# A change to a kernel

A Trainium2 kernel in raw Bass. Each change is traced through the code before it is run; then its result is given, and at the end why.

## The inputs

From the reference program:

~~~python
kernel_name = 'mk_decoder_preln_d2_seqx_r8_54b733'
~~~

The reference program's inputs, by name, type and shape:

~~~text
x: float32 [64, 64, 128]
ctx_1024: float32 [64, 64, 128]
mask_1x1xSxS2_bk0: bool [1, 1, 64, 64]
L0_attn_w_dw: float32 [128, 3]
L0_attn_w_pw: float32 [128, 128]
L0_attn_w_qkv: float32 [384, 128]
L0_attn_w_o: float32 [128, 128]
L0_attn_w_gate: float32 [128, 128]
L0_attn_b_gate: float32 [128]
L0_attn_ln_g: float32 [128]
L0_attn_ln_b: float32 [128]
L0_attn_w_moe_gate: float32 [4, 128]
L0_attn_w1: float32 [4, 512, 128]
L0_attn_b1: float32 [4, 512]
L0_attn_w2: float32 [4, 128, 512]
L0_attn_b2: float32 [4, 128]
L0_xattn_g1: float32 [128]
L0_xattn_b1: float32 [128]
L0_xattn_g2: float32 [128]
L0_xattn_b2: float32 [128]
L0_xattn_Wq: float32 [128, 1024]
L0_xattn_Wkv: float32 [128, 2048]
L0_xattn_Wout: float32 [1024, 128]
L0_ffn_router_w: float32 [8, 128]
L0_ffn_rg: float32 [8, 128, 512]
L0_ffn_ru: float32 [8, 128, 512]
L0_ffn_rd: float32 [8, 512, 128]
L0_ffn_sg: float32 [128, 1024]
L0_ffn_su: float32 [128, 1024]
L0_ffn_sd: float32 [1024, 128]
L1_attn_Wq: float32 [128, 128]
L1_attn_bq: float32 [128]
L1_attn_Wk: float32 [128, 128]
L1_attn_bk: float32 [128]
L1_attn_Wv: float32 [128, 128]
L1_attn_bv: float32 [128]
L1_attn_Wo: float32 [128, 128]
L1_attn_bo: float32 [128]
L1_xattn_Wq: float32 [128, 1024]
L1_xattn_Wk: float32 [128, 1024]
L1_xattn_Wv: float32 [128, 1024]
L1_xattn_Wo: float32 [1024, 128]
L1_xattn_rel_bias: float32 [16, 32]
L1_ffn_router_w: float32 [8, 128]
L1_ffn_router_b: float32 [8]
L1_ffn_expert_w: float32 [8, 128, 128]
L1_ffn_expert_b: float32 [8, 128]
~~~

## The kernel

This version passes the check below. Parts that the changes do not touch are left out, as marked.

~~~python
from contextlib import ExitStack
import concourse.bass as bass
from concourse import mybir
import numpy as np
F32 = mybir.dt.float32
U32 = mybir.dt.uint32
U8 = mybir.dt.uint8
ALU = mybir.AluOpType
ACT = mybir.ActivationFunctionType
AX = mybir.AxisListType
P = 128
D = 128
SEQ = 64
# ... lines 14 to 19 left out
N = GT * P
H = 16
HP = H // 2
DH0 = D // H
DHX = 64
# ... lines 25 to 45 left out
def over(ap, axis, count):
    shape = list(ap.shape)
    return ap.unsqueeze(axis).broadcast_to(shape[:axis] + [count] + shape[axis:])
# ... lines 49 to 57 left out
        self.stats = sem(name + "_stats")
        self.var = sem(name + "_var")
        self.rstd = sem(name + "_rstd")
        self.normed = sem(name + "_normed")
def step_of(g, d):
    return g, d
def count(step, per, extra):
    g, d = step
    return per * g + (per * d + extra)
def reach(engine, sem, value):
    if not isinstance(value, int) or value > 0:
        engine.wait_ge(sem, value)
def run_steps(engine, steps, body, depth=2, lead=1):
# ... lines 71 to 79 left out
def is_first(step):
    return isinstance(step[0], int) and step[1] == 0
def later(step, n):
    return step_of(step[0], step[1] + n)
def norm_stats(dve, m, step, src, sem, count_of_norms, before, tiles=2):
    total = tiles * count_of_norms
# ... lines 86 to 93 left out
def norm_root(pool, m, step, sem, count_of_norms, before, tiles=2):
    pool.wait_ge(sem.var, count(step, count_of_norms, before + 1))
    pool.tensor_tensor(m.rstd[:, 0:tiles], m.var_eps[:, 0:tiles], m.minus_half[:, 0:tiles], ALU.pow).then_inc(sem.rstd, 1)
def norm_apply(dve, m, step, src, dst, sem, count_of_norms, before, tiles=2):
# ... lines 98 to 104 left out
    l.NORMS = 3
    l.FOLDS = 4
    def sb(name, shape):
        return ctx.enter_context(nc.sbuf_tensor("xa_" + name, shape, F32))
    def sem(name):
        return stage_semaphore(nc, m, "xa_" + name)
    l.cn = sb("cn", [P, 2, D])
    l.xn = sb("xn", [P, 2, D])
    l.lat = sb("lat", [P, 2, D])
    l.kvT = sb("kvT", [P, 2, l.SB, 2 * SEQ])
    l.ln = NormSemaphores(sem, "ln")
# ... lines 116 to 142 left out
    NS = 2 * P
# ... lines 144 to 160 left out
        def sb(name, shape):
            return ctx.enter_context(nc.sbuf_tensor("la_" + name, shape, F32))
        def sem(name):
            return stage_semaphore(nc, m, "la_" + name)
        xn = sb("xn", [P, GT, D])
# ... lines 166 to 181 left out
        attnT = sb("attnT", [P, N])
# ... lines 183 to 187 left out
        top = sb("top", [P, GT])
# ... lines 189 to 197 left out
        ln = NormSemaphores(sem, "ln")
# ... lines 199 to 212 left out
        exp_ready = sem("exp_ready")
# ... lines 214 to 218 left out
        inverse_ready = sem("inverse_ready")
        kpar_ready = sem("kpar_ready")
        qpairs_ready = sem("qpairs_ready")
        scores_done = sem("scores_done")
        scores_ready = sem("scores_ready")
        num_done = sem("num_done")
        attn_ready = sem("attn_ready")
        gate_done = sem("gate_done")
        gate_ready = sem("gate_ready")
        out_done = sem("out_done")
# ... lines 229 to 684 left out
    STEPS = TILES // 2
    SB = 2 * P // SEQ
    NS = 2 * P
    KEYS = 2 * SEQ
    UNITS = 8
    UP = HP // 2
    PROJ = HP
    NORMS = 3
    LEAD = 2
    LAG = 2
    with ExitStack() as ctx:
        def sb(name, shape):
            return ctx.enter_context(nc.sbuf_tensor("xa_" + name, shape, F32))
        def sem(name):
            return stage_semaphore(nc, m, "xa_" + name)
        qk_fold, vo_fold = latent.qk_fold, latent.vo_fold
        cn, xn, lat, kvT = latent.cn, latent.xn, latent.lat, latent.kvT
# ... lines 702 to 704 left out
        qT = sb("qT", [P, 2, SB, H, SEQ])
        probs = sb("probs", [P, 4, UP, KEYS])
        probsT = sb("probsT", [P, 2, UP * P])
        top = sb("top", [P, 4, UP])
        total = sb("total", [P, 4, UP])
        attnT = sb("attnT", [P, 2, H, P])
        bank = m.bank
        TURN_BANK, ATTN_BANK, OUT_BANK, PROJ_BANK, IN_BANK = 2, 3, 4, 5, 7
        ln, kv_turned, kvT_ready = latent.ln, latent.kv_turned, latent.kvT_ready
# ... lines 714 to 716 left out
        proj_done = sem("proj_done")
        q_ready = sem("q_ready")
        scores_done = sem("scores_done")
        top_ready = sem("top_ready")
        less_top = sem("less_top")
        exp_ready = sem("exp_ready")
        sum_ready = sem("sum_ready")
        inverse_ready = sem("inverse_ready")
        probs_ready = sem("probs_ready")
        probs_turned = sem("probs_turned")
        probsT_ready = sem("probsT_ready")
        attn_done = sem("attn_done")
        attn_ready = sem("attn_ready")
        out_done = sem("out_done")
        x_added = sem("x_added")
# ... lines 732 to 736 left out
        def exists(step):
            return not isinstance(step[0], int) or step[0] + step[1] >= 0
        def unit(u):
            n = u % UNITS
            return n // 2, n % 2
# ... lines 742 to 774 left out
                def turn(step, u):
                    reach(pe, probs_ready, count(step, UNITS, u + 1))
                    reach(pe, probsT_ready, count(step, UNITS, u))
                    for n in range(UP):
                        mm = pe.transpose(bank(TURN_BANK)[:, P * n:P * n + P], probs[:, u % 4, n, :], w["ident"][:])
                    mm.then_inc(probs_turned, 1)
# ... lines 781 to 834 left out
                def copy(step, k, n):
                    act.wait_ge(proj_done, count(step, PROJ, n + 1))
                    act.activation(qT[:, k, :, 2 * n:2 * n + 2, :].rearrange("p s a q -> p a s q"),
                                   bank(PROJ_BANK + n % 2).rearrange("p (a s q) -> p a s q", a=2, q=SEQ), ACT.Copy)\
                        .then_inc(q_ready, 1)
# ... lines 840 to 964 left out
    UNITS = FS * GROUPS
# ... lines 966 to 969 left out
        def sb(name, shape, dtype=F32):
            return ctx.enter_context(nc.sbuf_tensor("rt_" + name, shape, dtype))
        def sem(name):
            return stage_semaphore(nc, m, "rt_" + name)
# ... lines 974 to 978 left out
        top = sb("top", [P, T])
        ranked = sb("ranked", [P, 2, T])
        pair_sum = sb("pair_sum", [P, T])
        first = sb("first", [P, T])
        equal = sb("equal", [P, E1, T])
        chosen = sb("chosen", [P, 2, E1, T])
        mask = sb("mask", [P, E1, T])
        summed = sb("summed", [P, E1, T])
# ... lines 987 to 994 left out
        bank = m.bank
# ... lines 996 to 999 left out
        ln = NormSemaphores(sem, "ln")
# ... lines 1001 to 1009 left out
        exp_ready = sem("exp_ready")
# ... lines 1011 to 1277 left out
def run_experts(nc, m):
    HALF = CAP // 2
    UNITS = 2 * FR
    PARTS = 3
    w = m.w
    with ExitStack() as ctx:
        def sb(name, shape):
            return ctx.enter_context(nc.sbuf_tensor("ex_" + name, shape, F32))
        def sem(name):
            return stage_semaphore(nc, m, "ex_" + name)
# ... lines 1288 to 1294 left out
        bank = m.bank
# ... lines 1296 to 1311 left out
        with nc.Block(no_gpsimd_drain=True) as block:
# ... lines 1313 to 1321 left out
            def _(pe):
# ... lines 1323 to 1335 left out
                def body(e, k, ahead):
# ... lines 1337 to 1339 left out
                    for n in range(UNITS):
                        half, f = n // FR, n % FR
# ... lines 1342 to 1398 left out
            def _(dve):
                def body(e, k, ahead):
                    if ahead < 0:
                        return
                    for n in range(UNITS):
                        half, f = n // FR, n % FR
# ... lines 1405 to 1408 left out
def slot_tiles(rows, e):
    return rows.rearrange("(e c p) d -> e p c d", c=CT, p=P)[bass.ds(e, 1)].rearrange("e p c d -> p (e c) d")
def biased_buffers(nc, m, ctx):
    b = Shared()
    INNER_TILES = 2
    def sb(name, shape, dtype=F32):
# ... lines 1415 to 1421 stand in the diff
    b.qT = [sb("qT_even", [P, H, P])]
    b.kT = [sb("kT_even", [P, H, P])]
    b.v = [sb("v_even", [P, INNER_TILES, INNER])]
    b.ln = NormSemaphores(sem, "ln")
    b.bias_ready = sem("bias_ready")
    b.in_turned = sem("in_turned")
    b.in_ready = sem("in_ready")
    b.proj_done = sem("proj_done")
    b.proj_even = sem("proj_even")
    b.proj_odd = sem("proj_odd")
    b.proj_banks = (6, 2)
    return b
def causal_attention(nc, m, biased):
    w = m.w
    STEPS = TILES // 2
    NS = 2 * P
    SB = NS // SEQ
    UNITS = 2
# ... lines 1440 to 1442 left out
    J = H // 4
# ... lines 1444 to 1447 left out
    with ExitStack() as ctx:
        def sb(name, shape):
            return ctx.enter_context(nc.sbuf_tensor("ca_" + name, shape, F32))
        def sem(name):
            return stage_semaphore(nc, m, "ca_" + name)
# ... lines 1453 to 1455 left out
        xn = sb("xn", [P, 2, D])
# ... lines 1457 to 1462 left out
        probs = sb("probs", [P, 2, 2 * HP, SEQ])
        probsT = sb("probsT", [P, 2, 2, J, P])
        top = sb("top", [P, 2, 2 * HP])
        rden = sb("rden", [P, NS])
        attnT = sb("attnT", [P, NS])
        mask_bits = ctx.enter_context(nc.sbuf_tensor("ca_mask_bits", [P, SEQ], U8))
        mask = sb("mask", [P, SEQ])
        hidden = sb("hidden", [P, SEQ])
        bank = m.bank
        TURN_BANK, ATTN_BANK, QK_BANK, ROW_BANK = 4, 5, 6, 7
        ln = NormSemaphores(sem, "ln")
# ... lines 1474 to 1490 left out
        scores_done = sem("scores_done")
        top_ready = sem("top_ready")
        less_top = sem("less_top")
        exp_ready = sem("exp_ready")
        probs_turned = sem("probs_turned")
        probsT_ready = sem("probsT_ready")
        attn_done = sem("attn_done")
        inverse_ready = sem("inverse_ready")
        attn_ready = sem("attn_ready")
        out_done = sem("out_done")
        x_added = sem("x_added")
        loaded_mask = sem("loaded_mask")
        bias_step = sem("bias_step")
# ... lines 1504 to 1521 left out
        with nc.Block() as block:
# ... lines 1523 to 1762 left out
                def exp(step, u):
                    act.wait_ge(less_top, count(step, UNITS, u + 1))
                    act.activation(probs[:, u], probs[:, u], ACT.Exp, scale=float(DH0) ** -0.5).then_inc(exp_ready, 1)
# ... lines 1766 to 1819 left out
            def _(pool):
# ... lines 1821 to 1847 left out
                for step in range(4, STEPS):
                    pool.wait_ge(ln.normed, 2 * step)
# ... lines 1850 to 1854 left out
            def _(dve):
# ... lines 1856 to 1861 left out
                def next_normed(first):
                    reach(dve, biased.in_turned, first)
                    norm_apply(dve, m, step_of(0, first), next_tile(first), lambda t: biased.xn[:, t, :], biased.ln, 1, 0, NEXT_NORMS)
                def copy_next_q(n):
                    dve.wait_ge(biased.proj_done, n + 1)
                    dve.tensor_copy(next_q(n), next_q_bank(n)).then_inc(biased.proj_odd, 1 if n < 2 else 5)
                def scale_mask():
                    dve.wait_ge(loaded_mask, 32)
# ... lines 1870 to 1881 stand in the diff
                    norm_stats(dve, m, step, row(step), ln, 1, 0)
                def normed(step):
                    reach(dve, hT_turned, count(step, 1, 0))
                    norm_apply(dve, m, step, row(step), lambda t: xn[:, t, :], ln, 1, 0)
                def softmax(step, u):
                    def by_quarter(ap):
                        return ap.rearrange("p (g n) k -> p g n k", g=QUARTERS)
                    scores = m.ps[:, 0:QUARTERS, 0:NS].rearrange("p g (n k) -> p g n k", k=SEQ)
                    dve.wait_ge(scores_done, count(step, UNITS, u + 1))
                    dve.tensor_reduce(top[:, u].rearrange("p (g n) -> p g n", g=QUARTERS), scores, AX.X, ALU.max).then_inc(top_ready, 1)
                    reach(dve, probs_turned, count(step, 2 * UNITS, 2 * u - 2))
                    dve.wait_ge(top_ready, count(step, UNITS, u + 1))
                    dve.tensor_tensor(by_quarter(probs[:, u]), scores, by_quarter(over(top[:, u], 2, SEQ)), ALU.subtract)\
                        .then_inc(less_top, 1)
                def normalise(step, k):
                    dve.wait_ge(attn_done, count(step, UNITS, UNITS))
                    dve.reciprocal(rden[:], bank(ATTN_BANK)[:, NS:]).then_inc(inverse_ready, 1)
                    dve.wait_ge(inverse_ready, count(step, 1, 1))
                    dve.tensor_tensor(attnT[:], bank(ATTN_BANK)[:, 0:NS], rden[:], ALU.mult).then_inc(attn_ready, 1)
                def add(step):
                    dve.wait_ge(out_done, count(step, 1, 1))
                    out = m.X[:, bass.ds(count(step, 2, 0), 2), :]
                    dve.tensor_tensor(out, bank(ROW_BANK)[:, 0:NS].rearrange("p (t n) -> p t n", n=P), out, ALU.add)\
                        .then_inc(x_added, 1)
                def body(step, k, ahead):
                    here, before = ahead >= 0, has(step, 1)
# ... lines 1908 to 1944 left out
                for first in range(2):
                    stats(step_of(0, first))
                    normed(step_of(0, first))
                run_steps(dve, STEPS, body, DEPTH, LEAD)
                dve.wait_ge(x_added, STEPS)
def biased_attention(nc, m, b, route):
    w = m.w
    STEPS = TILES // 2
    NS = 2 * P
# ... lines 1954 to 1961 stand in the diff
    with ExitStack() as ctx:
        def sb(name, shape, dtype=F32):
# ... lines 1964 to 1970 stand in the diff
        kT = b.kT + [sb("kT_odd", [P, H, P])]
        v = b.v + [sb("v_odd", [P, 2, INNER])]
        probs = sb("probs", [P, 4, UH, 2, SEQ])
        probsT = sb("probsT", [P, 2, UH, P])
        top = sb("top", [P, 4, 2 * UH])
        total = sb("total", [P, 4, 2 * UH])
        attnT = sb("attnT", [P, 2, HP, P])
        bank = m.bank
        TURN_BANK, ATTN_BANK, OUT_BANK = 7, 3, 5
        ln, bias_ready, in_turned, in_ready = b.ln, b.bias_ready, b.in_turned, b.in_ready
# ... lines 1981 to 1987 stand in the diff
        exp_ready = sem("exp_ready")
        sum_ready = sem("sum_ready")
        inverse_ready = sem("inverse_ready")
        probs_ready = sem("probs_ready")
        probs_turned = sem("probs_turned")
        probsT_ready = sem("probsT_ready")
        attn_done = sem("attn_done")
        attn_ready = sem("attn_ready")
        out_done = sem("out_done")
        x_added = sem("x_added")
        top_turned = sem("top_turned")
        topT_ready = sem("topT_ready")
        topT_kept = sem("topT_kept")
# ... lines 2001 to 2022 stand in the diff
                pe.wait_ge(m.loaded_biased, 32)
                pe.wait_ge(m.loaded_top, 16)
                def turn_inputs(step):
                    pe.wait_ge(ln.normed, count(step, NORMS, NORMS))
                    pe.wait_ge(rows_ready, count(step, 1, -1))
                    copied(pe, step, -2)
                    for n, src in enumerate((xn, rows)):
                        for t in range(2):
# ... lines 2031 to 2086 stand in the diff
                        mm = pe.matmul(bank(OUT_BANK)[:, P * t:P * t + P], attnT[:, t, hp, :], w["bo1"][:, hp, :],
                                       start=(hp == 0), stop=(hp == HP - 1))
                    mm.then_inc(out_done, 1)
                def turn_top(top):
                    without_inputs = max(top[0] + top[1] + LAG + 2 - STEPS, 0)
                    pe.wait_ge(ln.normed, count(top, NORMS, NORMS * (LAG + 3) - 2) - 2 * without_inputs)
                    reach(pe, top_logits_ready, count(top, 1, 0))
                    for t in range(2):
# ... lines 2095 to 2136 stand in the diff
            def _(act):
                def inputs(step):
# ... lines 2139 to 2186 stand in the diff
                pool.wait_ge(m.loaded_ctx, 16)
                def input_rows(step):
                    reach(pool, in_turned, count(step, 1, 0))
                    pool.tensor_copy(rows[:], m.C[:, bass.ds(count(step, 2, 0), 2), :]).then_inc(rows_ready, 1)
                def keep_top(top):
                    pool.wait_ge(topT_ready, count(top, 1, 1))
# ... lines 2193 to 2230 stand in the diff
                        if isinstance(step[0], int):
                            src = step_of(0, min(max(src[0] + src[1], 0), STEPS - 1))
                        return m.X[:, bass.ds(count(src, 2, t % 2), 1), :]
                    return tile
                def stats(step):
                    top = later(step, -2 - LAG)
                    if exists(top):
                        dve.wait_ge(x_added, count(top, 1, 1))
                    norm_stats(dve, m, step, row(step), ln, 1, 0, NORMS)
                def normed(step, tiles):
# ... lines 2241 to 2326 stand in the diff
    w = m.w
    r = Shared()
    PARTS = (slice(0, TILES - GT), slice(TILES - GT, TILES))
    def sb(name, shape):
        return ctx.enter_context(nc.sbuf_tensor("te_" + name, shape, F32))
    prob = sb("prob", [P, TILES, E1])
    top = sb("top", [P, TILES])
    total = sb("total", [P, TILES])
    first = sb("first", [P, TILES])
# ... lines 2336 to 2338 left out
    r.exp_ready = stage_semaphore(nc, m, "te_exp_ready")
    r.ROUTED = 10
    def less_top(dve, part):
        at, done = PARTS[part], r.ROUTED * part
        dve.tensor_reduce(top[:, at], m.top_logits[:, at], AX.X, ALU.max).then_inc(r.routed, 1)
        dve.wait_ge(r.routed, done + 1)
        dve.tensor_tensor(prob[:, at], m.top_logits[:, at], over(top[:, at], 2, E1), ALU.subtract).then_inc(r.routed, 1)
    def exponentials(act, part):
        at = PARTS[part]
        act.wait_ge(r.routed, r.ROUTED * part + 2)
        act.activation(prob[:, at], prob[:, at], ACT.Exp).then_inc(r.exp_ready, 1)
    def choose(dve, part):
        at, done = PARTS[part], r.ROUTED * part
# ... lines 2352 to 2369 left out
    r.less_top, r.exponentials, r.choose = less_top, exponentials, choose
    return r
def top_expert(nc, m, route):
# ... lines 2373 to 2377 left out
    with ExitStack() as ctx:
        def sb(name, shape, dtype=F32):
            return ctx.enter_context(nc.sbuf_tensor("te_" + name, shape, dtype))
        def sem(name):
            return stage_semaphore(nc, m, "te_" + name)
# ... lines 2383 to 2385 left out
        summed = sb("summed", [P, 2, D])
        parts = sb("parts", [P, 2, E1, D])
        bank = m.bank
        BIAS_BANK = 6
        ln = NormSemaphores(sem, "ln")
# ... lines 2391 to 2576 left out
def decoder(nc, dram, out):
    with ExitStack() as ctx:
# ... lines 2579 to 2581 left out
        def sb(name, shape, dtype=F32):
            return ctx.enter_context(nc.sbuf_tensor(name, shape, dtype))
        def sem(name):
            return ctx.enter_context(nc.semaphore(name))
        m.X = sb("X", [P, TILES, D])
        m.C = sb("C", [P, TILES, D])
        m.ps = ctx.enter_context(nc.psum_tensor("ps", [P, 8, 512], F32))
        m.bank = lambda n: m.ps[:, n, :]
# ... lines 2590 to 2595 left out
        m.bias_values = sb("bias_values", [P, SEQ * HP])
# ... lines 2597 to 2599 left out
        m.top_logits = sb("top_logits", [P, TILES, E1])
# ... lines 2601 to 2668 left out
        route = top_route(nc, m, ctx)
# ... lines 2670 to 2782 left out
~~~

## The check

Each version is built for the chip and then run in the instruction-level simulator with its race detector on. The run must end, and the outputs must be finite and agree with the reference within bounds. A version can fail by a data race, a semaphore race, a deadlock, NaN or inf, wrong values, a read of memory that it has not written, or a refusal by the build. The simulator fills memory that was never written with NaN and refuses most reads of bytes that still belong to an earlier tile.

## Change 1, to the kernel above

~~~diff
--- before.py
+++ after.py
@@ -1415,7 +1415,6 @@
         return ctx.enter_context(nc.sbuf_tensor("ba_" + name, shape, dtype))
     def sem(name):
         return stage_semaphore(nc, m, "ba_" + name)
-    b.scaled_mask = sb("scaled_mask", [P, SEQ])
     b.bias = sb("bias", [P, HP, SEQ])
     b.xn = sb("xn", [P, 4, D])
     b.inT = sb("inT", [P, 2, 2 * P])
@@ -1870,12 +1869,11 @@
                     dve.tensor_copy(mask[:], mask_bits[:]).then_inc(bias_step, 1)
                     dve.wait_ge(bias_step, 1)
                     dve.tensor_scalar(hidden[:], mask[:], 1.0, -LOWEST, ALU.subtract, ALU.mult).then_inc(bias_step, 1)
-                    dve.tensor_scalar(biased.scaled_mask[:], mask[:], DHX ** -0.5, None, ALU.mult).then_inc(bias_step, 1)
                 def mask_bias():
                     dve.wait_ge(bias_loaded, 32)
-                    dve.tensor_tensor(biased.bias[:], m.bias_values[:].rearrange("p (h k) -> p h k", h=HP), over(mask[:], 1, HP),
-                                      ALU.mult).then_inc(bias_step, 1)
-                    dve.wait_ge(bias_step, 4)
+                    dve.scalar_tensor_tensor(out=biased.bias[:], in0=m.bias_values[:].rearrange("p (h k) -> p h k", h=HP),
+                                             scalar=DHX ** 0.5, in1=over(mask[:], 1, HP), op0=ALU.mult, op1=ALU.mult).then_inc(bias_step, 1)
+                    dve.wait_ge(bias_step, 3)
                     dve.tensor_tensor(biased.bias[:], biased.bias[:], over(hidden[:], 1, HP), ALU.add).then_inc(biased.bias_ready, 1)
                 def stats(step):
                     dve.wait_ge(combined, count(step, ADDS, ADDS))
@@ -1954,8 +1952,8 @@
     UNITS = 4
     UH = HP // 2
     PROJ = 12
+    HEADS_PROJ = 8
     COPIES = PROJ // 2
-    PER_SLOT = PROJ // UNITS
     NORMS = 4
     LEAD = 3
     LAG = 2
@@ -1964,7 +1962,7 @@
             return ctx.enter_context(nc.sbuf_tensor("ba_" + name, shape, dtype))
         def sem(name):
             return stage_semaphore(nc, m, "ba_" + name)
-        scaled_mask, bias, xn, inT = b.scaled_mask, b.bias, b.xn, b.inT
+        bias, xn, inT = b.bias, b.xn, b.inT
         topT = sb("topT", [P, 2, P])
         rows = sb("rows", [P, 2, D])
         qT = b.qT + [sb("qT_odd", [P, H, P])]
@@ -1981,7 +1979,6 @@
         proj_done, proj_even, proj_odd = b.proj_done, b.proj_even, b.proj_odd
         rows_ready = sem("rows_ready")
         scores_done = sem("scores_done")
-        masked = sem("masked")
         biased = sem("biased")
         top_ready = sem("top_ready")
         less_top = sem("less_top")
@@ -2001,22 +1998,18 @@
         keep_begun = sem("keep_begun")
         top_logits_done = sem("top_logits_done")
         top_logits_ready = sem("top_logits_ready")
-        def unit(u):
-            return u % UNITS // 2, u % 2
         def copied(engine, step, n):
             reach(engine, (proj_even, proj_odd)[n % 2], count(step, COPIES, n // 2 + 1))
         def projected(k, n):
-            if n < 8:
+            if n < HEADS_PROJ:
                 return (qT, kT)[n // 4][k][:, 4 * (n % 4):4 * (n % 4) + 4, :].rearrange("p h n -> p (h n)")
-            return v[k][:, (n - 8) // 2, N * (n % 2):N * (n % 2 + 1)]
+            return v[k][:, (n - HEADS_PROJ) // 2, N * (n % 2):N * (n % 2 + 1)]
         def proj_bank(n):
             return bank(b.proj_banks[n % 2])
         def exists(step):
             return not isinstance(step[0], int) or step[0] + step[1] >= 0
         def by_head(u):
             return probs[:, u % 4].rearrange("p h b k -> p (h b) k")
-        def softmax_late(step, ahead, s):
-            return not (s == 0 and is_first(step)) and (ahead >= 1 or ahead == 0 and s == 0)
         with nc.Block() as block:
             @block.tensor
             def _(pe):
@@ -2031,56 +2024,59 @@
                             mm = pe.transpose(proj_bank(0)[:, NS * n + P * t:NS * n + P * t + P], src[:, t, :],
                                               w["ident"][:])
                     mm.then_inc(in_turned, 1)
-                def projection(step, n):
+                def project_heads(step, n):
                     if n == 0:
                         pe.wait_ge(in_ready, count(step, 1, 1))
                     copied(pe, step, n - 2)
-                    if n < 8:
-                        tokens = inT[:, n // 4, :].rearrange("p (t b q) -> p b t q", t=2, b=2)
-                        for h in range(4):
-                            at = DHX * (4 * (n % 4) + h)
+                    tokens = inT[:, n // 4, :].rearrange("p (t b q) -> p b t q", t=2, b=2)
+                    for h in range(4):
+                        at = DHX * (4 * (n % 4) + h)
+                        for seq in range(2):
+                            mm = pe.matmul(proj_bank(n)[SEQ * seq:SEQ * seq + SEQ, P * h:P * h + P],
+                                           (w["bq"], w["bk"])[n // 4][:, at:at + DHX], tokens[:, seq], start=True, stop=True)
+                    mm.then_inc(proj_done, 1)
+                def project_values(step, n):
+                    copied(pe, step, n - 2)
+                    t = (n - HEADS_PROJ) // 2
+                    pe.matmul(proj_bank(n), inT[:, 1, P * t:P * t + P], w["bv1"][:, N * (n % 2):N * (n % 2 + 1)],
+                              start=True, stop=True).then_inc(proj_done, 1)
+                def score(step, k, t):
+                    copied(pe, step, HEADS_PROJ - 2)
+                    copied(pe, step, HEADS_PROJ - 1)
+                    reach(pe, biased, count(step, UNITS, 2 * t))
+                    at = slice(SEQ * t, SEQ * t + SEQ)
+                    for half in range(2):
+                        for n in range(UH * half, UH * half + UH):
                             for seq in range(2):
-                                mm = pe.matmul(proj_bank(n)[SEQ * seq:SEQ * seq + SEQ, P * h:P * h + P],
-                                               (w["bq"], w["bk"])[n // 4][:, at:at + DHX], tokens[:, seq], start=True, stop=True)
-                    else:
-                        t = (n - 8) // 2
-                        mm = pe.matmul(proj_bank(n), inT[:, 1, P * t:P * t + P], w["bv1"][:, N * (n % 2):N * (n % 2 + 1)],
-                                       start=True, stop=True)
-                    mm.then_inc(proj_done, 1)
-                def score(k, u):
-                    t, half = unit(u)
-                    at = slice(SEQ * t, SEQ * t + SEQ)
-                    for n in range(UH):
-                        for seq in range(2):
-                            part = slice(SEQ * seq, SEQ * seq + SEQ)
-                            for par in range(2):
-                                head = 2 * (UH * half + n) + par
-                                mm = pe.matmul(bank(seq)[SEQ * par:SEQ * par + SEQ, SEQ * n:SEQ * n + SEQ],
-                                               qT[k][part, head, at], kT[k][part, head, at], start=True, stop=True)
+                                part = slice(SEQ * seq, SEQ * seq + SEQ)
+                                for par in range(2):
+                                    mm = pe.matmul(bank(seq)[SEQ * par:SEQ * par + SEQ, SEQ * n:SEQ * n + SEQ],
+                                                   qT[k][part, 2 * n + par, at], kT[k][part, 2 * n + par, at],
+                                                   start=True, stop=True)
                     mm.then_inc(scores_done, 1)
-                def turn(step, u):
-                    reach(pe, probs_ready, count(step, UNITS, u + 1))
-                    reach(pe, probsT_ready, count(step, UNITS, u))
-                    for n in range(UH):
-                        mm = pe.transpose(bank(TURN_BANK)[:, P * n:P * n + P],
-                                          probs[:, u % 4, n].rearrange("p b k -> p (b k)"), w["ident"][:])
-                    mm.then_inc(probs_turned, 1)
-                def attend(k, u):
-                    t, half = unit(u)
-                    for n in range(UH):
+                def attend(step, k, t):
+                    copied(pe, step, PROJ - 2)
+                    copied(pe, step, PROJ - 1)
+                    pe.wait_ge(probsT_ready, count(step, UNITS, 2 * t + 2))
+                    reach(pe, attn_ready, count(step, 2, t))
+                    for n in range(HP):
                         for par in range(2):
-                            head = 2 * (UH * half + n) + par
+                            head = 2 * n + par
                             for seq in range(2):
                                 part = slice(SEQ * seq, SEQ * seq + SEQ)
                                 mm = pe.matmul(bank(ATTN_BANK + seq)[DHX * par:DHX * par + DHX, SEQ * n:SEQ * n + SEQ],
                                                v[k][part, t, DHX * head:DHX * head + DHX],
-                                               probsT[part, u % 2, n, SEQ * par:SEQ * par + SEQ], start=True, stop=True)
+                                               probsT[part, n // UH, n % UH, SEQ * par:SEQ * par + SEQ], start=True, stop=True)
                     mm.then_inc(attn_done, 1)
-                def attendable(step, u):
-                    pe.wait_ge(probsT_ready, count(step, UNITS, u + 1))
-                    reach(pe, attn_ready, count(step, UNITS, u))
+                def turn(step, u):
+                    pe.wait_ge(probs_ready, count(step, UNITS, u + 1))
+                    reach(pe, probsT_ready, count(step, UNITS, u))
+                    for n in range(UH):
+                        mm = pe.transpose(bank(TURN_BANK)[:, P * n:P * n + P],
+                                          probs[:, u, n].rearrange("p b k -> p (b k)"), w["ident"][:])
+                    mm.then_inc(probs_turned, 1)
                 def project(step, t):
-                    pe.wait_ge(attn_ready, count(step, UNITS, 2 * t + 2))
+                    pe.wait_ge(attn_ready, count(step, 2, t + 1))
                     if t == 0:
                         reach(pe, x_added, count(step, 1, 0))
                     for hp in range(HP):
@@ -2095,42 +2091,49 @@
                         mm = pe.transpose(bank(OUT_BANK)[:, NS + P * t:NS + P * t + P], xn[:, 2 + t, :], w["ident"][:])
                     mm.then_inc(top_turned, 1)
                 def top_logits(top):
-                    pe.wait_ge(topT_ready, count(top, 1, 1))
                     for t in range(2):
                         mm = pe.matmul(bank(OUT_BANK)[:, NS + E1 * t:NS + E1 * t + E1],
                                        topT[:, t, :], w["router1"][:], start=True, stop=True)
                     mm.then_inc(top_logits_done, 1)
                 def body(step, k, ahead):
                     here, before = ahead >= 0, not is_first(step)
-                    top = later(step, -LAG)
-                    for s in range(UNITS):
-                        if s == 3 and exists(top):
-                            turn_top(top)
-                        if ahead >= 1:
-                            for n in range(PER_SLOT):
-                                projection(later(step, 1), PER_SLOT * s + n)
-                        if s == 0 and ahead == 0:
-                            copied(pe, step, PROJ - 2)
-                            copied(pe, step, PROJ - 1)
-                        if ahead == 0:
-                            reach(pe, masked, count(step, UNITS, s))
-                            score(k, s)
-                        if before and s % 2:
-                            if s == 3 and exists(top):
-                                pe.wait_ge(topT_ready, count(top, 1, 1))
-                            project(later(step, -1), s // 2)
-                        if s == 3 and exists(top):
-                            top_logits(top)
-                        if here and s >= 2 or before and s < 2:
-                            turn(step, s - 2)
-                        if s == UNITS - 1 and ahead >= 2:
-                            turn_inputs(later(step, 2))
-                        if ahead >= 1:
-                            reach(pe, masked, count(step, UNITS, s))
-                            score(k, s)
-                        if here and s >= 3 or before and s < 3:
-                            attendable(step, s - 3)
-                            attend(k if s >= 3 else 1 - k, s - 3)
+                    top, last, coming = later(step, -LAG), later(step, -1), later(step, 1)
+                    if here:
+                        score(step, k, 0)
+                    if before:
+                        attend(last, 1 - k, 0)
+                    if ahead >= 1:
+                        for n in range(HEADS_PROJ):
+                            project_heads(coming, n)
+                    if before:
+                        turn(last, 2)
+                        project(last, 0)
+                        turn(last, 3)
+                    if here:
+                        score(step, k, 1)
+                    if before:
+                        attend(last, 1 - k, 1)
+                    if here:
+                        turn(step, 0)
+                    if ahead >= 1:
+                        project_values(coming, HEADS_PROJ)
+                        project_values(coming, HEADS_PROJ + 1)
+                    if here:
+                        turn(step, 1)
+                    if exists(top):
+                        turn_top(top)
+                    if ahead >= 1:
+                        project_values(coming, HEADS_PROJ + 2)
+                    if exists(top):
+                        pe.wait_ge(topT_ready, count(top, 1, 1))
+                    if before:
+                        project(last, 1)
+                    if exists(top):
+                        top_logits(top)
+                    if ahead >= 1:
+                        project_values(coming, HEADS_PROJ + 3)
+                    if ahead >= 2:
+                        turn_inputs(later(step, 2))
                 for n in range(STEPS + 1):
                     body(step_of(0, n), n % 2, min(2, STEPS - 1 - n))
             @block.scalar
@@ -2139,48 +2142,62 @@
                     act.wait_ge(in_turned, count(step, 1, 1))
                     act.activation(inT[:].rearrange("p a n -> p (a n)"), proj_bank(0), ACT.Copy).then_inc(in_ready, 1)
                 def copy(step, k, n):
-                    if n % 2 == 0:
-                        act.wait_ge(proj_done, count(step, PROJ, n + 1))
-                        act.activation(projected(k, n), proj_bank(n), ACT.Copy).then_inc(proj_even, 1)
+                    act.wait_ge(proj_done, count(step, PROJ, n + 1))
+                    act.activation(projected(k, n), proj_bank(n), ACT.Copy).then_inc(proj_even, 1)
                 def exp(step, u):
                     act.wait_ge(less_top, count(step, UNITS, u + 1))
-                    act.activation(probs[:, u % 4], probs[:, u % 4], ACT.Exp).then_inc(exp_ready, 1)
+                    act.activation(probs[:, u], probs[:, u], ACT.Exp, scale=DHX ** -0.5).then_inc(exp_ready, 1)
+                def copy_turned(step, u):
+                    act.wait_ge(probs_turned, count(step, UNITS, u + 1))
+                    reach(act, attn_done, count(step, 2, u // 2))
+                    act.activation(probsT[:, u % 2].rearrange("p a n -> p (a n)"), bank(TURN_BANK), ACT.Copy)\
+                        .then_inc(probsT_ready, 1)
+                def copy_attended(step, t):
+                    act.wait_ge(attn_done, count(step, 2, t + 1))
+                    reach(act, out_done, count(step, 2, t - 1))
+                    act.activation(attnT[:, t].rearrange("p h (b q) -> p b h q", q=SEQ),
+                                   m.ps[:, ATTN_BANK:ATTN_BANK + 2, :].rearrange("p b (h q) -> p b h q", q=SEQ),
+                                   ACT.Copy).then_inc(attn_ready, 1)
                 def top_rows(top):
                     act.wait_ge(top_turned, count(top, 1, 1))
                     reach(act, topT_kept, count(top, 1, 0))
                     act.activation(topT[:], tiles_of(bank(OUT_BANK)[:, NS:]), ACT.Copy).then_inc(topT_ready, 1)
                 def body(step, k, ahead):
                     here, before = ahead >= 0, not is_first(step)
-                    top = later(step, -LAG)
-                    for s in range(UNITS):
-                        if s == 3 and exists(top):
-                            top_rows(top)
-                        if ahead >= 1:
-                            for n in range(PER_SLOT):
-                                copy(later(step, 1), 1 - k, PER_SLOT * s + n)
-                        if softmax_late(step, ahead, s):
-                            exp(step, s - 1)
-                        if s == 2 and ahead < 0:
-                            route.exponentials(act, 0)
-                        if here and s >= 2 or before and s < 2:
-                            u = s - 2
-                            act.wait_ge(probs_turned, count(step, UNITS, u + 1))
-                            reach(act, attn_done, count(step, UNITS, u - 1))
-                            act.activation(probsT[:, u % 2].rearrange("p a n -> p (a n)"), bank(TURN_BANK), ACT.Copy)\
-                                .then_inc(probsT_ready, 1)
-                        if s == UNITS - 1 and ahead >= 2:
-                            inputs(later(step, 2))
-                        if here and s >= 3 or before and s < 3:
-                            u = s - 3
-                            t, half = unit(u)
-                            act.wait_ge(attn_done, count(step, UNITS, u + 1))
-                            if half == 0:
-                                reach(act, out_done, count(later(step, 0 if u >= 0 else -1), 2, t - 1))
-                            act.activation(attnT[:, t, UH * half:UH * half + UH, :].rearrange("p h (b q) -> p b h q", q=SEQ),
-                                           m.ps[:, ATTN_BANK:ATTN_BANK + 2, 0:UH * SEQ].rearrange("p b (h q) -> p b h q", q=SEQ),
-                                           ACT.Copy).then_inc(attn_ready, 1)
-                        if ahead == 0:
-                            exp(step, s)
+                    top, last, coming = later(step, -LAG), later(step, -1), later(step, 1)
+                    if before:
+                        copy_attended(last, 0)
+                    if ahead >= 1:
+                        copy(coming, 1 - k, 0)
+                    if here:
+                        exp(step, 0)
+                    if ahead >= 1:
+                        copy(coming, 1 - k, 2)
+                    if here:
+                        exp(step, 1)
+                    if ahead >= 1:
+                        copy(coming, 1 - k, 4)
+                        copy(coming, 1 - k, 6)
+                    if before:
+                        copy_turned(last, 2)
+                        copy_turned(last, 3)
+                        copy_attended(last, 1)
+                    if ahead < 0:
+                        route.exponentials(act, 0)
+                    if here:
+                        copy_turned(step, 0)
+                        exp(step, 2)
+                    if ahead >= 1:
+                        copy(coming, 1 - k, 8)
+                    if here:
+                        exp(step, 3)
+                        copy_turned(step, 1)
+                    if exists(top):
+                        top_rows(top)
+                    if ahead >= 1:
+                        copy(coming, 1 - k, 10)
+                    if ahead >= 2:
+                        inputs(later(step, 2))
                 run_steps(act, STEPS, body, lead=LEAD)
             @block.gpsimd
             def _(pool):
@@ -2193,38 +2210,34 @@
                     reach(pool, keep_begun, count(top, 1, 0))
                     pool.tensor_tensor(m.pool_spare[:, 0, :], m.minus_half[:], m.minus_half[:], ALU.add).then_inc(keep_begun, 1)
                     pool.tensor_copy(m.turned_rows[:, bass.ds(count(top, 2, 0), 2), :], topT[:]).then_inc(topT_kept, 1)
-                def add_bias(step, u):
-                    part = bias[:, UH * (u % 2):UH * (u % 2) + UH, :]
-                    pool.wait_ge(masked, count(step, UNITS, u + 1))
-                    pool.tensor_tensor(probs[:, u % 4], probs[:, u % 4], over(part, 2, 2), ALU.add).then_inc(biased, 1)
+                def less(step, u):
+                    pool.wait_ge(top_ready, count(step, UNITS, u + 1))
+                    pool.tensor_tensor(by_head(u), by_head(u), over(top[:, u], 2, SEQ), ALU.subtract).then_inc(less_top, 1)
+                def normalise(step, u):
+                    pool.wait_ge(inverse_ready, count(step, UNITS, u + 1))
+                    pool.tensor_tensor(by_head(u), by_head(u), over(total[:, u], 2, SEQ), ALU.mult).then_inc(probs_ready, 1)
                 def body(step, k, ahead):
-                    if ahead < 0:
+                    if ahead < 0 or exists(later(step, -LAG - 1)):
                         keep_top(later(step, -LAG - 1))
-                    for s in range(UNITS if ahead >= 0 else 1):
-                        if s == 0 and ahead >= 0 and exists(later(step, -LAG - 1)):
-                            keep_top(later(step, -LAG - 1))
-                        first = ahead == 0 or s % 2 == 0
-                        if s == 1 and ahead >= 1 or s == 0 and ahead < 0:
-                            norm_root(pool, m, later(step, 2), ln, 1, 0, NORMS)
-                        if ahead >= 0 and first:
-                            add_bias(step, s)
-                        if s >= 1 or not is_first(step):
-                            u = s - 1
-                            pool.wait_ge(inverse_ready, count(step, UNITS, u + 1))
-                            pool.tensor_tensor(by_head(u), by_head(u), over(total[:, u % 4], 2, SEQ), ALU.mult)\
-                                .then_inc(probs_ready, 1)
-                        if ahead >= 0 and not first:
-                            add_bias(step, s)
-                        if s == 1 and ahead == 0:
-                            norm_root(pool, m, later(step, 2), ln, 1, 0, NORMS)
-                        if s == 1 and ahead >= 2:
-                            input_rows(later(step, 2))
-                pool.wait_ge(bias_ready, 1)
+                    if ahead >= 0:
+                        less(step, 0)
+                        less(step, 1)
+                        normalise(step, 0)
+                        normalise(step, 1)
+                    norm_root(pool, m, later(step, 2), ln, 1, 0, NORMS)
+                    if ahead >= 2:
+                        input_rows(later(step, 2))
+                    if ahead >= 0:
+                        less(step, 2)
+                        less(step, 3)
+                        normalise(step, 2)
+                        normalise(step, 3)
                 run_steps(pool, STEPS, body, lead=LEAD)
                 keep_top(step_of(0, STEPS - 2))
             @block.vector
             def _(dve):
                 dve.wait_ge(m.loaded_top, 16)
+                dve.wait_ge(bias_ready, 1)
                 def row(step):
                     def tile(t):
                         src = later(step, -2 - LAG) if t >= 2 else step
@@ -2241,86 +2254,78 @@
                     top = later(step, -2 - LAG)
                     dve.wait_ge(ln.rstd, count(step, 1, 1))
                     if 0 in tiles:
-                        if isinstance(step[0], int) and step[0] + step[1] >= STEPS:
-                            return
                         reach(dve, in_turned, count(step, 1, 0))
                     if 2 in tiles and exists(top):
                         reach(dve, top_turned, count(top, 1, 0))
                     for t in tiles:
                         dve.tensor_scalar(xn[:, t, :], row(step)(t), m.mean_var[:, t, 0:1], m.rstd[:, t:t + 1],
                                           ALU.subtract, ALU.mult).then_inc(ln.normed, 1)
-                def mask_scores(step, u):
-                    dve.wait_ge(scores_done, count(step, UNITS, u + 1))
+                def bias_and_top(step, u):
+                    half = u % 2
+                    dve.wait_ge(scores_done, count(step, 2, u // 2 + 1))
                     reach(dve, probs_turned, count(step, UNITS, u - 3))
-                    dve.tensor_tensor(probs[:, u % 4].rearrange("p n b k -> p b n k"),
-                                      m.ps[:, 0:2, 0:UH * SEQ].rearrange("p b (n k) -> p b n k", k=SEQ),
-                                      over(over(scaled_mask[:], 1, UH), 1, 2), ALU.mult).then_inc(masked, 1)
+                    dve.tensor_tensor(probs[:, u].rearrange("p n b k -> p b n k"),
+                                      m.ps[:, 0:2, UH * SEQ * half:UH * SEQ * (half + 1)].rearrange("p b (n k) -> p b n k", k=SEQ),
+                                      over(bias[:, UH * half:UH * half + UH, :], 1, 2), ALU.add).then_inc(biased, 1)
+                    dve.wait_ge(biased, count(step, UNITS, u + 1))
+                    dve.tensor_reduce(top[:, u], by_head(u), AX.X, ALU.max).then_inc(top_ready, 1)
                 def top_scores(top):
                     dve.wait_ge(top_logits_done, count(top, 1, 1))
                     dve.tensor_tensor(m.top_logits[:, bass.ds(count(top, 2, 0), 2), :],
                                       bank(OUT_BANK)[:, NS:NS + 2 * E1].rearrange("p (t e) -> p t e", e=E1),
                                       over(w["router_b"][:], 1, 2), ALU.add).then_inc(top_logits_ready, 1)
                 def copy(step, k, n):
-                    if n % 2:
-                        dve.wait_ge(proj_done, count(step, PROJ, n + 1))
-                        dve.tensor_copy(projected(k, n), proj_bank(n)).then_inc(proj_odd, 1)
+                    dve.wait_ge(proj_done, count(step, PROJ, n + 1))
+                    dve.tensor_copy(projected(k, n), proj_bank(n)).then_inc(proj_odd, 1)
                 def summed(step, u):
                     dve.wait_ge(exp_ready, count(step, UNITS, u + 1))
-                    dve.tensor_reduce(total[:, u % 4], by_head(u), AX.X, ALU.add).then_inc(sum_ready, 1)
+                    dve.tensor_reduce(total[:, u], by_head(u), AX.X, ALU.add).then_inc(sum_ready, 1)
                     dve.wait_ge(sum_ready, count(step, UNITS, u + 1))
-                    dve.reciprocal(total[:, u % 4], total[:, u % 4]).then_inc(inverse_ready, 1)
-                def less(step, u):
-                    dve.wait_ge(biased, count(step, UNITS, u + 1))
-                    dve.tensor_reduce(top[:, u % 4], by_head(u), AX.X, ALU.max).then_inc(top_ready, 1)
-                    dve.wait_ge(top_ready, count(step, UNITS, u + 1))
-                    dve.tensor_tensor(by_head(u), by_head(u), over(top[:, u % 4], 2, SEQ), ALU.subtract).then_inc(less_top, 1)
+                    dve.reciprocal(total[:, u], total[:, u]).then_inc(inverse_ready, 1)
+                def add(step):
+                    dve.wait_ge(out_done, count(step, 2, 2))
+                    out = m.X[:, bass.ds(count(step, 2, 0), 2), :]
+                    dve.tensor_tensor(out, bank(OUT_BANK)[:, 0:NS].rearrange("p (t n) -> p t n", n=P), out, ALU.add)\
+                        .then_inc(x_added, 1)
                 def body(step, k, ahead):
                     here, before = ahead >= 0, not is_first(step)
-                    for s in range(UNITS):
-                        if s == 2 and ahead >= 0:
-                            normed(later(step, 2), (2, 3))
-                        if ahead >= 1:
-                            copy(later(step, 1), 1 - k, PER_SLOT * s)
-                        if s == 3 and ahead >= 1:
-                            summed(step, 1)
-                            copy(later(step, 1), 1 - k, PER_SLOT * s + 1)
-                        if s == 2 and ahead >= 1:
-                            copy(later(step, 1), 1 - k, PER_SLOT * s + 1)
-                        if softmax_late(step, ahead, s):
-                            less(step, s - 1)
-                        if s < 2 and ahead >= 1:
-                            copy(later(step, 1), 1 - k, PER_SLOT * s + 1)
-                        if ahead >= 1:
-                            copy(later(step, 1), 1 - k, PER_SLOT * s + 2)
-                        if s == 1 and ahead >= 1:
-                            stats(later(step, 2))
-                        if s == 3 and ahead >= 1:
-                            normed(later(step, 2), (0, 1))
-                            summed(step, 2)
-                        if ahead == 0 or s % 2 == 0 and ahead >= 1:
-                            mask_scores(step, s)
-                        if ahead == 0 and s or s == 0 and before:
-                            summed(step, s - 1)
-                        if ahead >= 1 and s == 1:
-                            summed(step, 0)
-                        if s % 2 and ahead >= 1:
-                            mask_scores(step, s)
-                        if s == 0 and ahead < 0 or s == 1 and ahead == 0:
-                            stats(later(step, 2))
-                        if s == 1 and ahead < 0:
-                            normed(later(step, 2), (2, 3))
-                        if ahead == 0:
-                            less(step, s)
-                        if s == 1 and ahead < 0:
-                            route.less_top(dve, 0)
-                            route.choose(dve, 0)
-                        if s == 3 and exists(later(step, -LAG)):
-                            top_scores(later(step, -LAG))
-                        if s == 3 and before:
-                            dve.wait_ge(out_done, count(step, 2, 0))
-                            out = m.X[:, bass.ds(count(step, 2, -2), 2), :]
-                            dve.tensor_tensor(out, bank(OUT_BANK)[:, 0:NS].rearrange("p (t n) -> p t n", n=P), out, ALU.add)\
-                                .then_inc(x_added, 1)
+                    top, last, coming = later(step, -LAG), later(step, -1), later(step, 1)
+                    if here:
+                        bias_and_top(step, 0)
+                        bias_and_top(step, 1)
+                    if ahead >= 1:
+                        copy(coming, 1 - k, 1)
+                    if here:
+                        summed(step, 0)
+                    if ahead >= 1:
+                        copy(coming, 1 - k, 3)
+                    if here:
+                        summed(step, 1)
+                    if ahead >= 1:
+                        copy(coming, 1 - k, 5)
+                    stats(later(step, 2))
+                    if ahead >= 1:
+                        copy(coming, 1 - k, 7)
+                    if here:
+                        bias_and_top(step, 2)
+                        bias_and_top(step, 3)
+                    normed(later(step, 2), (2, 3))
+                    if ahead < 0:
+                        route.less_top(dve, 0)
+                        route.choose(dve, 0)
+                    if ahead >= 1:
+                        copy(coming, 1 - k, 9)
+                    if here:
+                        summed(step, 2)
+                        summed(step, 3)
+                    if ahead >= 2:
+                        normed(later(step, 2), (0, 1))
+                    if exists(top):
+                        top_scores(top)
+                    if before:
+                        add(last)
+                    if ahead >= 1:
+                        copy(coming, 1 - k, 11)
                 run_steps(dve, STEPS, body, lead=LEAD)
                 dve.wait_ge(top_logits_ready, STEPS - 1)
 def top_route(nc, m, ctx):
~~~

### Trace

1. Diff in order.
 - `biased_buffers`: drops `scaled_mask`.
 - `scale_mask`/`mask_bias`: one op fewer, a fused op into `biased.bias`; `bias_step` wait 4 becomes 3.
 - Constants: `HEADS_PROJ = 8`; `PER_SLOT`, `unit`, `softmax_late` and semaphore `masked` go.
 - PE: `score` and `attend` cover all 8 head pairs (banks 0-1, 3-4); new order; `scores_done`, `attn_done`, `attn_ready` become 2 per step.
 - ACT: takes `scale=DHX ** -0.5`, copies whole attention banks, new order.
 - Pool: `add_bias` replaced by `less`; `bias_ready` wait dropped.
 - DVE: waits `bias_ready`; `bias_and_top` adds bias straight from PSUM; new order.

2. Bias setup. `bias_step` gets 1 (mask copy), 2 (`hidden`), 3 (fused product), so `wait_ge(bias_step, 3)` precedes the in-place add. The product is (bias·8)·mask, shape [P, 8, 64] for `in0`, `in1` and `out`, all SBUF at partition 0 and with an fp32 immediate. The final scale is 64^-0.5 = 1/8, so bias·8·1/8 restores the bias, and raw scores get 1/8. Does dropping the mask multiply matter? A masked entry now holds score + bias term + `hidden` = score + LOWEST rather than LOWEST. After subtracting the row maximum and scaling it underflows in Exp as long as LOWEST is large and the row has an unmasked key. LOWEST's definition is left out; its use as the mask filler is the same.

3. Who reads `bias` now? Only DVE, which begins with `dve.wait_ge(bias_ready, 1)`. Pool no longer touches it, so its dropped wait goes with its dropped read.

4. Score counts. `score(step, k, 0)` waits `biased` ≥ 4·step, t=1 waits 4·step+2. DVE posts `biased` after reading columns 256·half of banks 0-1, so two posts cover both halves before PE rewrites. `SEQ * n` for n=7 ends at 512: one bank exactly. `copied(step, 6)` and `copied(step, 7)` ask 6·step+4, the copies n=6 and 7. For step 0 the counts come from the causal stage, whose `proj_odd` jumps by 5 in `copy_next_q`. Could 4 be met early? The old first trip ran `projection(step 1, 0)` and n=1 asking 6 before scoring, so the totals reach 6; the copies sit in the earlier `nc.Block()`, whose drain precedes this one. Closed as far as printed lines show.

5. Attend. `probsT_ready` ≥ 4·step+2t+2 gives both turned units of a tile; `n // UH, n % UH` selects slot and pair. `copy_turned(step, u)` reuses slot u%2 after `attn_done` ≥ 2·step + u//2: u=2 waits for attend t=0, u=0 of the next step for the previous t=1. Banks 3 and 4 are reused after `attn_ready` ≥ 2·step+t. `attnT[:, t]` is rewritten after `out_done` ≥ 2·step+t-1, the previous step's projection of that t. All three agree with the increments.

6. `probs` slot reuse. `reach(dve, probs_turned, count(step, UNITS, u - 3))`: unit u of the previous step makes count 4·(step-1)+u+1 = 4·step+u-3. Equal. That transpose waited for `probs_ready`, hence for Pool's `less` and `normalise`, so `top[:, u]` and `total[:, u]` are free too.

7. Softmax chain: DVE add, `biased` wait, reduce max, `top_ready`; Pool subtract, `less_top`; ACT exp, `exp_ready`; DVE sum, wait, reciprocal, `inverse_ready`; Pool multiply, `probs_ready`; PE. Each link waits u+1. Pool's two ops touch equal partitions, so the cross-core warning of the Trainium skill's GPSIMD page does not bite, and Pool reads only SBUF.

8. Does a middle step s deadlock? PE: score 0 uses earlier counts; attend(s-1,0) needs `copy_turned(s-1,0)` and `(s-1,1)`, both in ACT's body s-1. The eight head projections need copies through n=5. ACT interleaves exp 0 and 1, which need Pool `less(0)`, `less(1)` and score 0 only. DVE interleaves `summed` 0 and 1, needing those exps. Closed. `turn(s-1,2)` needs Pool's body s-1; project 0 needs ACT's first instruction; `turn(s-1,3)` needs `copy_turned(s-1,2)`, behind copy 6, whose projection is already issued. Score 1 needs `biased` 4s+2, already past. DVE's `bias_and_top(2)` needs `probs_turned` 4s-1, issued before score 1.

9. Second half. `turn(s,0)` needs `normalise(s,0)`, before `norm_root` on Pool. `norm_root` needs `stats`, which DVE runs before units 2 and 3. `turn(s,1)` needs `copy_turned(s,0)`, which precedes exp 2 on ACT. `turn_top` needs normed 4·(s-2)+18 = 4s+10 = 4(s+2)+2, exactly after tiles (2, 3). Value 10 needs ACT copy 8, behind exp 2; value 11 needs DVE copy 9. `top_rows` sits after exp 3, which needs Pool `less(3)` only. `add` follows `top_logits`. `turn_inputs` needs `copy(coming,10)`, `rows_ready` s+1 and the four norms. No cycle appears.

10. First and last trips. Step 0: `before` false, `exists(top)` false, negative reaches are skipped. Step STEPS (ahead -1): attend, turns 2 and 3, both projections. `normed(…, (0, 1))` runs for `ahead >= 2` only; formerly ahead 1 returned early at step ≥ STEPS, so counts match. `without_inputs` = 2 gives 4·STEPS+6; posts are 4·STEPS + 2+2+2. `choose` waits for ACT `exponentials`, which follows `copy_attended(last, 1)`; that needs only PE work before `turn_top`. `less_top` follows `stats`' wait on `x_added` STEPS-1, posted after the latest `top_scores`.

11. Bank conflicts, cited by the Trainium skill's PSUM page per bank and quadrant. Bank 5: ACT reads it in `top_rows`, and PE waits `topT_ready` before `project(last, 1)`, as well as before `top_logits`. DVE reads it in `top_scores`, posted after all PE writes to it; `add` follows on DVE, and the next `project` waits `x_added`. Without a top, `add` waits `out_done` 2s. Banks 6 and 2 are guarded by `copied(n - 2)`. Bank 7 by `probsT_ready`. In banks 0-1 and 3-4 each row half `seq` has its own bank, so different row tiles never share one.

12. Buffers `qT`, `kT`, `v`: copies for s+1 write parity 1-k. The last reads, score(s-1,1) and attend(s-1,1), precede the matching projections on PE, whose matmuls complete in order per the Trainium skill's TensorE page, and the copies wait `proj_done`. `inT` is rewritten after `in_turned`, behind value 11.

13. No fault was found. The riskiest new access is DVE's `bias_and_top(step, 2)` over banks that PE rewrites whole; `reach(pe, biased, count(step, UNITS, 2 * t))` closes it. Residual doubt lies in the unprinted run_steps body and causal stage counts. The forecast is a pass.

Verdict before the run: it passes the check (chance of passing: 83 in 100).

### Result

The version passed the check. It also gave the right result on a Trainium2 chip.

## Why change 1 passed

A near version failed with a data race:

~~~text
PsumBankConflict: PSUM bank conflict (core 0): DVE READ(ps) and the earlier PE WRITE(ps) both use PSUM bank 0, partitions 0-31, and nothing orders them: the earlier instruction is PE instruction #7020 and engine DVE is only synchronized with PE instructions through #7007.
Prior Instruction I-10531 :  PE Matmult out=[dt.float32@ps_set+448:[[4096, 64], [1, 64]]] in=[dt.float32@ba_kT_even_set+1792:[[2048, 64], [1, 64]], dt.float32@ba_qT_even_set+1792:[[2048, 64], [1, 64]]] start_tensor_calc=True stop_tensor_calc=True tile_size=(64, 64) tile_position=(0, 0) 
[cut]
~~~

From that version to this one (the hunks that bear on the fault; one other is left out):

~~~diff
--- before.py
+++ after.py
@@ -2054,5 +2054,5 @@
                                                    qT[k][part, 2 * n + par, at], kT[k][part, 2 * n + par, at],
                                                    start=True, stop=True)
-                        mm.then_inc(scores_done, 1)
+                    mm.then_inc(scores_done, 1)
                 def attend(step, k, t):
                     copied(pe, step, PROJ - 2)
@@ -2124,11 +2123,14 @@
                     if exists(top):
                         turn_top(top)
+                    if ahead >= 1:
+                        project_values(coming, HEADS_PROJ + 2)
+                    if exists(top):
+                        pe.wait_ge(topT_ready, count(top, 1, 1))
                     if before:
                         project(last, 1)
-                    if ahead >= 1:
-                        project_values(coming, HEADS_PROJ + 2)
-                        project_values(coming, HEADS_PROJ + 3)
                     if exists(top):
                         top_logits(top)
+                    if ahead >= 1:
+                        project_values(coming, HEADS_PROJ + 3)
                     if ahead >= 2:
                         turn_inputs(later(step, 2))
@@ -2261,5 +2263,5 @@
                 def bias_and_top(step, u):
                     half = u % 2
-                    dve.wait_ge(scores_done, count(step, UNITS, u + 1))
+                    dve.wait_ge(scores_done, count(step, 2, u // 2 + 1))
                     reach(dve, probs_turned, count(step, UNITS, u - 3))
                     dve.tensor_tensor(probs[:, u].rearrange("p n b k -> p b n k"),
@@ -2319,10 +2321,10 @@
                     if ahead >= 2:
                         normed(later(step, 2), (0, 1))
+                    if exists(top):
+                        top_scores(top)
                     if before:
                         add(last)
                     if ahead >= 1:
                         copy(coming, 1 - k, 11)
-                    if exists(top):
-                        top_scores(top)
                 run_steps(dve, STEPS, body, lead=LEAD)
                 dve.wait_ge(top_logits_ready, STEPS - 1)
~~~

The easiest place to break was the hand-over of score banks 0 and 1 between PE and DVE. `score` now writes both column halves of both banks for one tile, and increments once, on its last matmul: `mm.then_inc(scores_done, 1)` outside `for half`. `bias_and_top` waits `count(step, 2, u // 2 + 1)`, so units 2t and 2t+1 both wait for the whole tile, and PE returns only after `reach(pe, biased, count(step, UNITS, 2 * t))`.

In the near version the increment stood inside `for half`, with DVE waiting `count(step, UNITS, u + 1)`. DVE could read columns 0 to 255 of bank 0 while PE wrote the other half. The message names that pair: a DVE read of `ps` against a PE matmul to `ps_set+448`, columns 448 to 511, bank 0, partitions 0-31. Disjoint columns do not help: the PSUM page's rule is per bank and quadrant, and the message applies it.

The near version also differs around bank 5: `add` could read it while `top_logits` wrote it, since `out_done` comes from `project`, before those matmuls. Here `top_scores`, which waits `top_logits_done`, precedes `add`. No run shows that second conflict; it is not run alone.

The trace in hindsight. The forecast was right. Steps 4 and 11 decided it, though step 4 says of the two `biased` posts that they "cover both halves before PE rewrites" and gives the opposite direction, DVE waiting for the whole tile, no line; step 13 names only the `biased` wait as closing it. Step 11 does see why `top_scores` must come before `add`.

Step 10 holds where it says "`less_top` follows `stats`' wait on `x_added` STEPS-1". In the last trip `later(step, 2)` is STEPS+2, so `top` in `stats` is STEPS+2-2-LAG, which is STEPS-2, and the wait is STEPS-1. DVE's `add` posts that count one trip earlier, behind that trip's `top_scores` in the same in-order queue, so the wait covers the latest logits. In the near version `top_scores` stood after `add`, and that wait alone would not have covered it. Steps 2, 4 and 13 rest on left-out lines. The pass settles their doubts for the simulator.

To carry over. When a change lets one engine fill a whole PSUM bank in parts, check that the consumer's wait covers every write to that bank and quadrant, not only the columns it reads, except a write before which the filling engine itself waits for that read.
